# A change to a kernel

A Trainium2 kernel in raw Bass for eight cores. Each change is traced through the code before it is run; then its result is given, and at the end why.

## The inputs

From the reference program:

~~~python
kernel_name = 'mk_vit_tower_cls_d2_tok_img768_r4_a4e19a'
~~~

The reference program's inputs, by name, type and shape, before any split over the cores:

~~~text
x: float32 [16, 3, 128, 128]
cls_tok: float32 [1, 1, 192]
L0_tok_ln1_g: float32 [768]
L0_tok_ln1_b: float32 [768]
L0_tok_W: float32 [768, 192]
L0_tok_b: float32 [192]
L0_tok_ln2_g: float32 [192]
L0_tok_ln2_b: float32 [192]
L0_attn_Wq: float32 [192, 192]
L0_attn_Wk: float32 [192, 192]
L0_attn_Wv: float32 [192, 192]
L0_attn_Wo: float32 [192, 192]
L0_ffn_attn_q: float32 [4, 192, 768]
L0_ffn_attn_k: float32 [4, 192, 768]
L0_ffn_attn_v: float32 [4, 192, 768]
L0_ffn_attn_o: float32 [4, 768, 192]
L0_ffn_ffn_wi: float32 [4, 192, 768]
L0_ffn_ffn_wo: float32 [4, 768, 192]
L0_ffn_ln1: float32 [4, 192]
L0_ffn_ln2: float32 [4, 192]
L0_ffn_ln_f: float32 [192]
L0_ffn_rel_emb: float32 [32, 12]
L0_ffn_gate_w: float32 [2, 192, 8]
L0_ffn_moe_w1: float32 [2, 8, 192, 768]
L0_ffn_moe_w2: float32 [2, 8, 768, 192]
L1_attn_sc_token: float32 [1, 196, 192]
L1_attn_W_qkv: float32 [192, 576]
L1_attn_W_proj: float32 [192, 192]
L1_attn_b_proj: float32 [192]
L1_ffn_w_fc_sh: float32 [192, 192]
L1_ffn_w_proj_sh: float32 [192, 192]
L1_ffn_w1: float32 [8, 192, 192]
L1_ffn_w2: float32 [8, 192, 192]
L1_ffn_router_w: float32 [8, 192]
L1_ffn_balance_bias: float32 [8]
~~~

## The kernel

This version passes the check below. Parts that the changes do not touch are left out, as marked.

~~~python
import numpy as np
import concourse.bass as bass
from concourse import mybir
from contextlib import ExitStack
F32 = mybir.dt.float32
U32 = mybir.dt.uint32
ALU = mybir.AluOpType
ACT = mybir.ActivationFunctionType
AX = mybir.AxisListType
CORES = 8
ALL_IMAGES, SIDE, PATCH, COLORS = 16, 8, 16, 3
IMAGES = ALL_IMAGES // CORES
NP = SIDE * SIDE
N = NP + 1
T = IMAGES * N
D, D0, D1 = 192, 128, 64
PIX = PATCH * PATCH * COLORS
PJ = PIX // 128
HEADS, DH, DK = 12, 16, 64
HP = 32
HG = 128 // HP
NG = HEADS // HG
F, FC = 768, 6
FH = FC // 2
HB = HEADS // 2
LAYERS, E = 4, 8
EPS5, EPS6 = 1e-5, 1e-6
MOE_LAYERS = (1, 3)
SC = 196
SCH = SC // 2
KEYS = SC + N
KT = 3
NBUCKETS, MAX_DISTANCE = 32, 128
BK = 128 // NBUCKETS
BGROUPS = -(-N // BK)
BSPLIT = (0, (BGROUPS + 1) // 2, BGROUPS)
W = PJ * D
RING = 20
WARM_UP = 18
VEC = {}
# ... lines 41 to 46 left out
NVEC = _at
ENTRIES = [("tok", W), ("a_qv", 3 * D * 2), ("a_k", 2 * HP * HEADS), ("a_o", 2 * D)]
# ... lines 49 to 55 left out
LOADS = ["tok", "a_qv", "a_k"]
# ... lines 57 to 65 left out
A_O_PARTS = 5 * HG + HG
PARTS = {"a_qv": 3, "a_o": A_O_PARTS, "b_sc": 3, "b_o": 3, "shared": 8, **{f"pair{_p}": 3 for _p in range(E // 2)}}
OUTS = {name: k for k, name in enumerate(["a", *(f"{_m}{_l}" for _l in range(LAYERS) for _m in "of"), "b", "r"])}
ENTRY = {name: k for k, (name, _) in enumerate(ENTRIES)}
LOAD = {name: k for k, name in enumerate(LOADS)}
ARRIVED = {name: 16 * sum(PARTS.get(LOADS[j], 1) for j in range(k % RING, k + 1, RING)) for name, k in LOAD.items()}
HALVED = {name: k for k, name in enumerate([*(f"f{_l}" for _l in MOE_LAYERS), "r"])}
def bucket_one_hot():
    rel = np.arange(N - 1, -N, -1)
    nb, exact = NBUCKETS // 2, NBUCKETS // 4
    n = np.abs(rel)
    scale = np.float32(np.log(MAX_DISTANCE / exact))
    large = exact + (np.log(np.maximum(n, 1).astype(np.float32) / np.float32(exact)) / scale
                     * np.float32(nb - exact)).astype(np.int32)
    bucket = (rel > 0) * nb + np.where(n < exact, n, np.minimum(large, nb - 1))
    hot = (np.arange(NBUCKETS)[:, None] == bucket[None, :]).astype(np.float32)
    return np.concatenate([np.pad(hot, ((0, 0), (b, 0)))[:, :2 * N - 1] for b in range(BK)], 0)
def constants():
    p = np.arange(128)
    ident = p[:, None] == p[None, :]
    halves = p[:, None] % D1 == p[None, :] % D1
    causal = np.where(np.arange(N)[None, :] >= p[:, None], 1.0, 0.5)
    return np.concatenate([ident, halves, causal], 1).astype(np.float32)
def spreads():
    sel = np.zeros((E, E + E // 2, 128), np.float32)
    for e in range(E):
        sel[e, e] = 1
        sel[e, E + e // 2, e % 2 * D1:e % 2 * D1 + D1] = 1
    return sel.reshape(E, -1)
class Count:
    def __init__(self, sem, per, start=0):
        self.sem, self.per, self.start = sem, per, start
    def at(self, step, n):
        return self.start + step * self.per + n
def wait(eng, c, step, n):
    if c.at(step, n) > 0:
        eng.wait_ge(c.sem, c.at(step, n))
def vit_tower(nc, a, out):
    ctx = ExitStack()
    with ctx:
        def sb(name, shape, dt=F32):
            return ctx.enter_context(nc.sbuf_tensor(name, shape, dt))
        def sem(name):
            return ctx.enter_context(nc.semaphore(name))
        def count(name, per=1, start=0):
            return Count(sem(name), per, start)
# ... lines 112 to 114 left out
        ident, halves, causal = cst[:, 0:128], cst[:, 128:256], cst[0:N, 256:256 + N]
# ... lines 116 to 123 left out
        ln_rstd = sb("ln_rstd", [128, T])
# ... lines 125 to 154 left out
        rq = sb("rq", [N, IMAGES])
# ... lines 156 to 158 left out
        def part(p, *shape):
            n = int(np.prod(shape))
            x = big[0:p, cut[0]:cut[0] + n]
            cut[0] += n
            assert cut[0] <= big.shape[1], cut
            names = "abcd"[:len(shape)]
            return x.rearrange(f"p ({' '.join(names)}) -> p {' '.join(names)}",
                               **dict(zip(names, shape))) if len(shape) > 1 else x
        P = part(N, 2, IMAGES, HB * N)
        PT = part(128, 2, IMAGES, HB * N)
# ... lines 169 to 173 left out
        X = part(128, PIX)
# ... lines 175 to 198 left out
        bank = ctx.enter_context(nc.psum_tensor("bank", [128, 8, 512], F32))
        def vecs(name, k=0, n=1):
            return vec[:, VEC[name][0] + k:VEC[name][0] + k + n]
# ... lines 202 to 269 left out
        b_qkv = sem("b_qkv")
        b_rq = sem("b_rq")
        b_qa, b_qd, b_kd, b_vd = (sem(f"b_{x}") for x in ("qa", "qd", "kd", "vd"))
# ... lines 273 to 287 left out
        def over(x, n):
            return x.unsqueeze(1).broadcast_to([x.shape[0], n, x.shape[1]])
        def chunks(x, n):
            return x[:, 0:n * T].rearrange("p (j t) -> p j t", j=n)
        A_SCORES, A_Y, A_SUMS = (4, 0), (4, 6), (5, 7)
        UNITS = [(h, i) for h in range(2) for i in range(IMAGES)]
        VBANK = ((4, 5), (6, 7))
        V_DONE = ((v_act, 1), (v_act, 2), (v_dve, 1), (v_act, 3))
        BU = HB * IMAGES
        PAIRS = [(0, g, k) for k in range(2) for g in range(NG)] + [(1, g, k) for g in range(NG) for k in range(2)]
        AHEAD = 3
        SPREAD_BANKS = (6, 7, 2, 3)
        HIDDEN = [((p, k), (p + 1, k), (p + k, 2)) for p in range(0, E // 2, 2) for k in range(2)]
        GROUPS = [(i, g) for i in range(IMAGES) for g in range(NG)]
# ... lines 302 to 330 left out
        def undivided(u):
            return PAIRS[u][2] == 0
        def transposed_bank(u):
            return 6 if u < BU - AHEAD else 2 * (u % AHEAD)
        def heads_of(u):
            i, g, k = PAIRS[u]
            return [(g * HG + x, slice(x * HP, (x + 1) * HP)) for x in (k, k + 2)]
        def context(i, g0=0, g1=NG):
            return yT[:, g0:g1, i * N:(i + 1) * N], bank[:, 7, (i * NG + g0) * N:(i * NG + g1) * N].rearrange("p (g n) -> p g n", g=g1 - g0)
        NORMED = ((0, 0, NG), (1, 0, NG - 1), (1, NG - 1, NG))
        R_BANKS = (6, 1, 3)
# ... lines 342 to 348 left out
            def twice(x):
                return x[:, D0:D].unsqueeze(1).broadcast_to([x.shape[0], 2, D1])
            def two(x):
                return x.rearrange("p (r c) -> p r c", r=2)
# ... lines 353 to 409 left out
        NVECS = 32
        DENSE = 3
        def slot(e):
            return 2 * (e // 2 % 2) + e % 2
        def loaded(eng, name):
            k = LOAD[name]
            eng.wait_ge(s_w[k % RING], ARRIVED[name])
            return ring[:, k % RING, :]
        @block.gpsimd
        def _(pool):
# ... lines 420 to 441 left out
            def times_gain(gain, layer):
                for c in range(2):
                    pool.tensor_scalar(ug_next[:, c, :], uT[:, c, :], vecs(gain, 2 * layer + c), None,
                                       ALU.mult).then_inc(n_next.sem, 1)
# ... lines 446 to 455 left out
                def by_head(u, x, op):
                    h, i = UNITS[u]
                    p = P[:, h, i, :].rearrange("p (h k) -> p h k", h=HB)
                    return pool.tensor_tensor(p, p, x[:, i, h * HB:(h + 1) * HB].unsqueeze(2).broadcast_to([N, HB, N]), op)
                def subtracted(u):
                    wait(pool, p_max, layer, u + 1)
                    by_head(u, mx, ALU.add).then_inc(p_sub.sem, 1)
# ... lines 463 to 478 left out
            pool.wait_ge(c_mem, 6)
            pool.memset(v[:, :, 0:2 * HEADS * HP].rearrange("p i (h d) -> p i h d", d=HP)[:, :, :, DH:DH + 1], 1.0).then_inc(c_mem, 1)
            wait(pool, y_0, OUTS[f"f{LAYERS - 1}"], 1)
            pool.memset(bP[:, :, :, KEYS:], 0.0)
            pool.tensor_copy(pick.rearrange("p (x c) -> p x c", x=HG), ident[:, DH::HP].unsqueeze(2).broadcast_to([128, HG, HP])).then_inc(c_mem, 1)
            for k in range(2):
                i, g0, g1 = NORMED[k]
# ... lines 486 to 493 left out
        def _(act):
            act.dma_start(X[:, 0:PIX // 2], a["patches"][:, 0:PIX // 2]).then_inc(s_x[0], 16)
            steps = [0]
            def power_of(dst, src, power, bias, scale, signal):
                steps[0] += 1
                act.activation(dst, src, ACT.Ln, bias=bias, scale=scale).then_inc(a_step, 1)
                act.wait_ge(a_step, steps[0])
                act.activation(dst, dst, ACT.Exp, scale=power).then_inc(signal, 1)
            def inverse_root(dst, src, eps, signal, scale=1.0):
                power_of(dst, src, -0.5, eps[:, :], scale, signal.sem)
            act.wait_ge(c_eps, 3)
            def ready(function):
                act.activation(unused[:, :], eps5[:, :], function)
# ... lines 507 to 511 left out
            for j in range(3):
                act.activation(Xt[:, j, :], bank[:, 0, j * 128:(j + 1) * 128], ACT.Identity,
                               scale=vecs("ln1_g", j), bias=vecs("ln1_b", j)).then_inc(t_xa, 1)
            wait(act, t_var, 1, 1)
            inverse_root(rs[:, :], mv[:, 1:2], eps5, t_rs)
            act.wait_ge(t_yt, 1)
            act.activation(hT[:, 0, :].rearrange("p (i n) -> p i n", n=N)[:, :, 1:N],
                           bank[:, 3, 0:128].rearrange("p (i n) -> p i n", n=NP), ACT.Identity,
                           scale=vecs("ln2_g"), bias=vecs("ln2_b")).then_inc(t_ha, 1)
            for s in range(2):
                act.wait_ge(t_bias, s + 1)
                k0, k1 = BSPLIT[s] * BK, min(N, BSPLIT[s + 1] * BK)
                act.activation(bias[:, :, k0:k1], bank[0:N, s, 0:(k1 - k0) * HEADS].rearrange("p (k h) -> p h k", h=HEADS),
                               ACT.Copy).then_inc(t_bev, 1)
            def column_root(layer, eps, scale=1.0):
                wait(act, n_ms, layer, 2)
                inverse_root(rcol[:, :], bank[0:N, 5, 0:IMAGES], eps[0:N], n_rc, scale=scale)
            def ln_block(k):
                for c in range(2):
                    wait(act, l_xc, k, c + 1)
                    act.activation(sq[:, c, :], xc[:, c, :], ACT.Square).then_inc(l_sq.sem, 1)
                wait(act, l_var, k, 1)
                if k == 1:
                    inverse_root(rstd[:, :], bank[:, 7, 0:T], eps56, n_rs, scale=1.0 + EPS6)
                    column_root(0, eps56, scale=1.0 + EPS6)
                inverse_root(ln_rstd[:, :], bank[:, 7, 0:T], eps5, l_rs)
            def own_blocks(heads, src, signal):
                for h in heads:
                    r = slice(h * HP, (h + 1) * HP)
                    act.activation(qz[r, :, :, h * N:(h + 1) * N],
                                   src[r, 0:NG * T].rearrange("p (g i n) -> p g i n", g=NG, i=IMAGES),
                                   ACT.Copy).then_inc(signal, 1)
            ln_block(0)
            act.wait_ge(c_mem, 1)
            for i in range(IMAGES):
                act.wait_ge(a_s, i + 1)
                act.activation(aP[:, i].rearrange("p g (x q) -> p x g q", x=HG),
                               bank[0:N, A_SCORES[i]:A_SCORES[i] + HG, 0:NG * N].rearrange("p x (g q) -> p x g q", g=NG), ACT.Square,
                               scale=DH ** -0.5, bias=ones[0:N, 0:1]).then_inc(a_sqr, 1)
            for i in range(IMAGES):
                act.wait_ge(a_z, i + 1)
                power_of(aR[:, i, :], bank[:, A_SUMS[i], 0:NG * N], -1.0, 0.0, 1.0, a_r)
            ln_block(1)
            def t5_squares(layer, which):
                for c in range(2):
                    wait(act, n_u, *((layer, 1 + c) if which else (layer - 1, 3 + c)))
                    act.activation(sq[:, c, :], uT[:, c, :], ACT.Square).then_inc(n_sq.sem, 1)
            def t5_norm(layer, which):
                t5_squares(layer, which)
                t5_root(layer, which)
            def t5_root(layer, which):
                wait(act, n_ms, layer, 1 + 2 * which)
                inverse_root(rstd[:, :], bank[:, 6 if which else 7, 0:T], eps6, n_rs)
                if not which and layer < LAYERS:
                    column_root(layer, eps6)
            def exp(layer, u):
                h, i = UNITS[u]
                wait(act, p_sub, layer, u + 1)
                act.activation(P[:, h, i, :], P[:, h, i, :], ACT.Exp).then_inc(p_exp.sem, 1)
            for layer in range(LAYERS):
# ... lines 572 to 575 left out
                for h in range(2):
                    wait(act, q_full, layer, h + 1)
                    act.activation(qT[:, h * FH:(h + 1) * FH, :], chunks(bank[:, h], FH), ACT.Copy).then_inc(q_ev.sem, 1)
                def values(u):
                    h, i = UNITS[u]
                    wait(act, v_full, layer, 2 * i + h + 1)
                    act.activation(v[0:N, i, h * HB * DK:(h + 1) * HB * DK], bank[0:N, VBANK[h][i], 0:HB * DK], ACT.Copy,
                                   scale=rcol[:, i:i + 1]).then_inc(v_act.sem, 1)
                def inverse_sums(u):
                    wait(act, c_full, layer, u + 1)
                    power_of(cR[:, u, :], bank[:, 4 + u, FH * N:2 * FH * N], -1.0, 0.0, 1.0, c_inv.sem)
                wait(act, n_rc, layer, 1)
                for u in range(3):
                    exp(layer, u)
                values(0)
                exp(layer, 3)
                values(1)
                values(3)
                for u in range(4):
                    inverse_sums(u)
                if layer not in MOE_LAYERS:
                    t5_squares(layer, 1)
                    wait(act, f_up, layer, 1)
                    act.activation(hid[:, 0, 0:FH, :], chunks(bank[:, 4], FH), ACT.Relu).then_inc(f_ev0.sem, 1)
                    t5_root(layer, 1)
                else:
# ... lines 602 to 606 left out
                    def spread_weights(k):
                        n = min(3, E - 3 * k)
                        wait(act, g_bc, m, k + 1)
                        act.activation(cwb[:, 3 * k:3 * k + n, :], chunks(bank[:, 6 + k % 2], n), ACT.Copy).then_inc(g_bev.sem, 1)
                    for e in range(E):
                        for s in range(2):
                            wait(act, e_up, m, 2 * e + s + 1)
                            if e == 3:
                                wait(act, f_dn, m, 1)
                            elif e > 3:
                                wait(act, e_dn, m, e - 3)
                            act.activation(hid[:, slot(e), s * FH:(s + 1) * FH, :],
                                           chunks(bank[:, (0, 4)[e % 2] + s], FH), ACT.Gelu).then_inc(e_act.sem, 1)
                        if e != 1 and e < 4:
                            spread_weights(e and e - 1)
                    ready(ACT.Ln)
            t5_norm(LAYERS, 0)
            act.wait_ge(c_mem, 7)
            for g in range(NG):
                act.wait_ge(b_sc, 1)
                for i in range(IMAGES):
                    act.activation(kcat[:, g, i, 0:SC], bank[:, g, 0:SC], ACT.Copy).then_inc(b_sca, 1)
            ln_block(2)
            act.wait_ge(b_qkv, 2)
            own_blocks((0, 2), bank[:, 6], b_qa)
            act.wait_ge(b_qkv, 3)
            act.activation(rq[:, :], bank[0:N, 7, IMAGES * D:IMAGES * D + IMAGES], ACT.Copy, scale=DH ** -0.5).then_inc(b_rq, 1)
            act.wait_ge(b_rq, 1)
            def exps(u):
                i, s = u // HB, 2 * (u % HB)
                act.wait_ge(b_mx, u + 1)
                for k in range(2):
                    last = act.activation(bP[:, i, s + k, 0:KEYS], bank[0:N, 2 * (u % AHEAD) + k, 0:KEYS], ACT.Exp,
                                          scale=rq[:, i:i + 1] if undivided(u) else 1.0, bias=mx[:, i, s + k:s + k + 1])
                last.then_inc(b_ex, 1)
            def inverse(k):
                i, g0, g1 = NORMED[k]
                act.wait_ge(b_sum, k + 1)
                power_of(bR[:, g0:g1, i * N:(i + 1) * N], bank[:, R_BANKS[k], 0:(g1 - g0) * N].rearrange("p (g n) -> p g n", g=g1 - g0), -1.0, 0.0, 1.0, b_inv)
            for u in range(AHEAD):
                exps(u)
            for u in range(0, BU, 2):
                act.wait_ge(b_pt, u + 1)
                act.activation(bPT[:, 0].rearrange("p t n -> p (t n)"), bank[0:SCH, transposed_bank(u), 0:KT * 2 * N],
                               ACT.Copy).then_inc(b_pa, 1)
                for k in (u + AHEAD, u + AHEAD + 1):
                    if k < BU:
                        exps(k)
                if u == BU - 4:
                    inverse(0)
            inverse(1)
            inverse(2)
            for c in range(2):
                wait(act, l_xc, 3, c + 1)
                act.activation(sq[:, c, :], xc[:, c, :], ACT.Square).then_inc(l_sq.sem, 1)
            act.wait_ge(r_log, 1)
            power_of(rcol[:, :], bank[0:N, 5, 2 * IMAGES * E:2 * IMAGES * E + IMAGES], -0.5, eps5[0:N], 1.0, r_col)
            act.wait_ge(r_col, 1)
            for i in range(IMAGES):
                act.activation(lg[:, i, :], bank[0:N, 5, i * E:(i + 1) * E], ACT.Exp, scale=rcol[:, i:i + 1]).then_inc(r_exp, 1)
            wait(act, l_var, 3, 1)
            power_of(rstd[:, :], bank[:, 7, 0:T], -1.0, eps5[:, :], 1.0, r_rs)
            for p in range(E // 2 + 1):
                act.wait_ge(r_up, p + 1)
                n = 3 if p else 2
                act.activation(r2[:, p, 0:n, :], chunks(bank[:, p], n), ACT.Relu).then_inc(r_rel, 1)
                act.wait_ge(r_rel, p + 1)
                act.activation(r2[:, p, 0:n, :], r2[:, p, 0:n, :], ACT.Square).then_inc(r_sqr, 1)
        @block.vector
        def _(dve):
            steps = [0]
            def step(ins):
                steps[0] += 1
                ins.then_inc(v_step, 1)
                dve.wait_ge(v_step, steps[0])
# ... lines 682 to 710 left out
            def divided(layer):
                wait(dve, n_rs, layer, 2)
                wait(dve, n_ug, layer, 4)
                for c in range(2):
                    dve.tensor_tensor(xn[:, c, :], ug[:, c, :], rstd[:, :], ALU.mult).then_inc(g_xn.sem, 1)
            def ln_block(k, meanwhile=None):
                wait(dve, l_mean, k, 1)
                for c in range(2):
                    dve.tensor_tensor(xc[:, c, :], hT[:, c, :], bank[:, 6, 0:T], ALU.subtract).then_inc(l_xc.sem, 1)
                if meanwhile:
                    meanwhile()
                if k == 1:
                    wait(dve, l_xc, k, 2)
                    for c in range(2):
                        dve.tensor_scalar(ug[:, c, :], xc[:, c, :], vecs("t5_ln1", c), None, ALU.mult).then_inc(n_ug.sem, 1)
                wait(dve, l_rs, k, 1)
                dve.tensor_tensor(uT[:, :, :], xc[:, :, :], over(ln_rstd[:, :], 2), ALU.mult).then_inc(l_done.sem, 1)
            def copy_halves(name, b):
                wait(dve, y_half, HALVED[name], 1)
                dve.tensor_copy(half_y[:, :], bank[:, b + 1, 0:T]).then_inc(y_copy.sem, 1)
# ... lines 731 to 733 left out
            dve.wait_ge(a_k, 1)
            dve.tensor_tensor(k3, chunks(bank[:, 1], NG), over(ln_rstd[:, :], NG), ALU.mult).then_inc(a_kd, 1)
            dve.wait_ge(a_q, 1)
            dve.tensor_tensor(q3.rearrange("p (g t) -> p g t", g=NG), chunks(bank[:, 0], NG), over(ln_rstd[:, :], NG),
                              ALU.mult).then_inc(a_qr, 1)
            dve.wait_ge(a_v, 1)
            dve.wait_ge(c_mem, 3)
            dve.tensor_copy(vp[:, :, :, 0:DH], bank[0:N, 2, 0:IMAGES * D].rearrange("p (i h d) -> p i h d", i=IMAGES, h=HEADS)
                            ).then_inc(a_vd, 1)
            for i in range(IMAGES):
# ... lines 744 to 762 left out
                def add():
                    dve.tensor_tensor(uT[:, c, :], uT[:, c, :], src, ALU.add).then_inc(n_u.sem, 1)
# ... lines 765 to 774 left out
            def biased(layer, u):
                h, i = UNITS[u]
                wait(dve, s_full, layer, u + 1)
                dve.scalar_tensor_tensor(P[:, h, i, :], bank[0:N, u, 0:HB * N], rcol[:, i:i + 1],
                                         bias[:, h * HB:(h + 1) * HB, :].rearrange("p h k -> p (h k)"),
                                         ALU.mult, ALU.add).then_inc(p_add.sem, 1)
            def largest(layer, u):
                h, i = UNITS[u]
                wait(dve, p_add, layer, u + 1)
                dve.tensor_reduce(mx[:, i, h * HB:(h + 1) * HB], P[:, h, i, :].rearrange("p (h k) -> p h k", h=HB), AX.X, ALU.max,
                                  negate=True).then_inc(p_max.sem, 1)
            def best_two(src, found=None):
                for i in range(IMAGES):
                    last = dve.max(top[:, i, :], src[:, i, :])
                step(last)
                if found:
                    found()
                for i in range(IMAGES):
                    last = dve.max_index(idx[:, i, :], top[:, i, :], src[:, i, :])
                step(last)
                step(dve.tensor_copy(idf[:, :, :], idx[:, :, :]))
            def one_hot(i, place, then, op, dst):
                if place:
                    return dve.tensor_scalar(dst[:, i, :], iot[:, i, :], idf[:, i, 1:2], then, ALU.is_equal, op)
                return dve.scalar_tensor_tensor(dst[:, i, :], iot[:, i, :], idf[:, i, 0:1], then, ALU.is_equal, op)
            dve.wait_ge(t_bev, 2)
            for layer in range(LAYERS):
# ... lines 802 to 809 left out
                def transposed(u):
                    h, i = UNITS[u]
                    wait(dve, pt_full, layer, u + 1)
                    dve.tensor_copy(PT[0:N, h, i, :], bank[0:N, u, 0:HB * N]).then_inc(pt_ev.sem, 1)
                def contexts(u):
                    h, i = UNITS[u]
                    wait(dve, c_inv, layer, u + 1)
                    dve.tensor_tensor(cT[:, h * FH:(h + 1) * FH, i * N:(i + 1) * N],
                                      bank[:, 4 + u, 0:FH * N].rearrange("p (j n) -> p j n", j=FH),
                                      cR[:, u, :].rearrange("p (j n) -> p j n", j=FH), ALU.mult).then_inc(c_ev.sem, 1)
                for u in range(4):
                    biased(layer, u)
                    largest(layer, u)
                transposed(0)
                transposed(1)
# ... lines 825 to 882 left out
            def shared_values():
                dve.wait_ge(b_sc, 2)
                dve.tensor_copy(vsp[:, :, :, 0:DH], bank[0:SCH, 5, 0:2 * D].rearrange("p (j h d) -> p j h d", j=2, h=HEADS)
                                ).then_inc(b_scd, 1)
            ln_block(2, shared_values)
            dve.wait_ge(b_qkv, 1)
            def by_token(r):
                x = ln_rstd[r, :].rearrange("p (i n) -> p i n", i=IMAGES).unsqueeze(1)
                return x.broadcast_to([x.shape[0], NG, IMAGES, N])
            dve.tensor_tensor(kcat[:, :, :, SC:KEYS], bank[:, 4, 0:NG * T].rearrange("p (g i n) -> p g i n", g=NG, i=IMAGES),
                              by_token(slice(0, 128)), ALU.mult).then_inc(b_kd, 1)
            dve.wait_ge(b_qkv, 2)
            for h in (1, 3):
                r = slice(h * HP, (h + 1) * HP)
                dve.scalar_tensor_tensor(qz[r, :, :, h * N:(h + 1) * N],
                                         bank[r, 6, 0:NG * T].rearrange("p (g i n) -> p g i n", g=NG, i=IMAGES), DH ** -0.5,
                                         by_token(slice(h * HP, (h + 1) * HP)), ALU.mult, ALU.mult).then_inc(b_qd, 1)
            def largest(u):
                i, s = u // HB, 2 * (u % HB)
                dve.wait_ge(b_s, u + 1)
                b0 = 2 * (u % AHEAD)
                m = mx[:, i, s:s + 2]
                last = dve.tensor_reduce(m, bank[0:N, b0:b0 + 2, 0:KEYS], AX.X, ALU.max, negate=True)
                if undivided(u):
                    step(last)
                    dve.wait_ge(b_rq, 1)
                    last = dve.tensor_scalar(m, m, rq[:, i:i + 1], None, ALU.mult)
                last.then_inc(b_mx, 1)
            def raw(k):
                dve.wait_ge(b_y, (HB, 2 * HB - 2)[k])
                dve.tensor_copy(*context(*NORMED[k])).then_inc(b_raw, 1)
            largest(0)
            dve.wait_ge(b_qkv, 3)
            dve.tensor_copy(vp[:, :, :, 0:DH], bank[0:N, 7, 0:IMAGES * D].rearrange("p (i h d) -> p i h d", i=IMAGES, h=HEADS)
                            ).then_inc(b_vd, 1)
            for u in range(1, AHEAD):
                largest(u)
            for u in range(BU):
                if u + AHEAD < BU:
                    largest(u + AHEAD)
                if u % 2:
                    if u == BU - 1:
                        raw(1)
                    dve.wait_ge(b_pt, u + 1)
                    dve.tensor_copy(bPT[:, 1].rearrange("p t n -> p (t n)"), bank[0:SCH, transposed_bank(u), 0:KT * 2 * N]).then_inc(b_pd, 1)
                if u == HB:
                    raw(0)
            i, g0, g1 = NORMED[2]
            dve.wait_ge(b_y, BU)
            dve.wait_ge(b_inv, 3)
            y, x = context(i, g0, g1)
            dve.tensor_tensor(y, x, bR[:, g0:g1, i * N:(i + 1) * N], ALU.mult).then_inc(b_end, 1)
            for c in range(2):
                wait(dve, (y_0, y_1)[c], OUTS["b"], 1)
                dve.scalar_tensor_tensor(hT[:, c, :], bank[:, c, 0:T], vecs("b_proj", c), hT[:, c, :],
                                         ALU.add, ALU.add).then_inc(b_res, 1)
            dve.wait_ge(b_res, 2)
            wait(dve, l_mean, 3, 1)
            for c in range(2):
                dve.tensor_tensor(xc[:, c, :], hT[:, c, :], bank[:, 6, 0:T], ALU.subtract).then_inc(l_xc.sem, 1)
            dve.wait_ge(r_exp, IMAGES)
            step(dve.tensor_scalar(lg[:, :, :], lg[:, :, :], 1.0, None, ALU.add))
            step(dve.reciprocal(lg[:, :, :], lg[:, :, :]))
            step(dve.tensor_tensor(cw, lg[:, :, :], over(vecs("balance", 0, E)[0:N], IMAGES), ALU.add))
# ... lines 947 to 970 left out
        def _(pe):
            def mm(dst, lhs, rhs, start, stop):
                return pe.matmul(dst, lhs, rhs, start=start, stop=stop)
            def both_chunks(dst, w0, w1, x, start=True, stop=True):
                mm(dst, w0, x[:, 0, :], start, False)
                return mm(dst, w1, x[0:D1, 1, :], False, stop)
            def chunk1(b, terms, start=True, stop=True, at=0):
                for j, (w, x) in enumerate(terms):
                    half = (at + j) % 2
                    r = slice(half * D1, (half + 1) * D1)
                    last = mm(bank[r, b + 1, 0:T], w[:, D0:D], x, start and j < 2, stop and j >= len(terms) - 2)
                return last
            def chunk0(b, terms, start=True, stop=True):
                for j, (w, x) in enumerate(terms):
                    last = mm(bank[:, b, 0:T], w[:, 0:D0], x, start and j == 0, stop and j == len(terms) - 1)
                return last
            def add_halves(name, b):
                wait(pe, y_copy, HALVED[name], 1)
                mm(bank[:, b + 1, 0:T], halves, half_y[:, :], True, True).then_inc(y_1.sem, 1)
            def whole(b, w, x, at, n):
                for j in range(at, at + n):
                    last = mm(bank[:, b, 0:T], w[:, j * 128:(j + 1) * 128], x[:, j, :], j == 0, j == FC - 1)
                return last
            def back(name, b, w, x, n):
                for c, y in enumerate((y_0, y_1)):
                    for k in range(n):
                        at = (2 * k + c) * D0
                        last = mm(bank[:, b + c, 0:T], w[:, at:at + D0], x[:, k, :], k == 0, k == n - 1)
                    last.then_inc(y.sem, 1)
            def blocks(w, x, n):
                return [(w[:, j * D:(j + 1) * D], x[:, j, :]) for j in range(n)]
            def moments(b, x):
                mm(bank[:, b, 0:T], mean_of[:, :], x[:, 0, :], True, False)
                return mm(bank[:, b, 0:T], mean_half[:, :], x[:, 1, :], False, True)
            def column_moments(layer):
                for i in range(IMAGES):
                    n, dst = slice(i * N, (i + 1) * N), bank[0:N, 5, i:i + 1]
                    mm(dst, sq[:, 0, n], mean_of[:, 0:1], True, False)
                    last = mm(dst, sq[:, 1, n], mean_half[:, 0:1], False, True)
                last.then_inc(n_ms.sem, 1)
            def keep_warm(n, b):
                for k in range(n):
                    mm(bank[:, b, 0:128], mean_of[:, :], mean_of[:, :], True, True)
            pe.wait_ge(c_mean, 2)
            keep_warm(WARM_UP, 7)
            pe.wait_ge(s_vec, NVECS)
            for s in range(2):
                pe.wait_ge(t_xn, s + 1)
                for c in range(3):
                    j = 3 * s + c
                    last = pe.transpose(bank[:, s, c * 128:(c + 1) * 128], Xn[:, j * 128:(j + 1) * 128], ident)
                last.then_inc(t_tr, 1)
            w = loaded(pe, "tok")
            mm(bank[:, 2, 0:D], ident, vecs("tok_b", 0, D), True, False)
            for j in range(PJ):
                if j < 3:
# ... lines 1027 to 1032 left out
            for s in range(2):
# ... lines 1034 to 1037 left out
                last.then_inc(t_bias, 1)
            keep_warm(4, 5)
            pe.wait_ge(t_yn, 2)
            for c in range(2):
                last = pe.transpose(bank[:, 3 + c, 0:128], yn[:, c * 128:(c + 1) * 128], ident)
            last.then_inc(t_yt, 1)
            keep_warm(3, 5)
            def ln_mean(k):
                moments(6, hT).then_inc(l_mean.sem, 1)
            def ln_var(k):
                wait(pe, l_sq, k, 2)
                moments(7, sq).then_inc(l_var.sem, 1)
            pe.wait_ge(c_cls, 2)
            pe.wait_ge(t_ha, 1)
            pe.wait_ge(t_hd, 1)
            ln_mean(0)
            keep_warm(3, 5)
            def keys_and_queries(bk, wk, bq, wq, x, norm, signals):
                n = HEADS * HP
                for g in range(NG):
                    mm(bank[:, bk, g * T:(g + 1) * T], wk[:, g * 128:(g + 1) * 128], x[:, 0, :], g == 0, False)
                ln_var(norm)
                for g in range(NG):
                    mm(bank[:, bq, g * T:(g + 1) * T], wq[:, g * 128:(g + 1) * 128], x[:, 0, :], g == 0, False)
                for g in range(NG):
                    at, end = slice(n + g * 128, n + (g + 1) * 128), g == NG - 1
                    last_k = mm(bank[:, bk, g * T:(g + 1) * T], wk[0:D1, at], x[0:D1, 1, :], False, end)
                    last_q = mm(bank[:, bq, g * T:(g + 1) * T], wq[D1:128, at], x[D1:128, 1, :], False, end)
                last_k.then_inc(signals[0], 1)
                last_q.then_inc(signals[1], 1)
            def values(b, w):
                for i in range(IMAGES):
                    dst, n = bank[0:N, b, i * D:(i + 1) * D], slice(i * N, (i + 1) * N)
                    mm(dst, uT[:, 0, n], w[:, 0:D], True, False)
                    last = mm(dst, uT[:, 1, n], w[:, D:2 * D], False, True)
                return last
            w, wk = loaded(pe, "a_qv"), loaded(pe, "a_k")
            wait(pe, l_xc, 0, 2)
            pe.wait_ge(t_bev, 2)
            keys_and_queries(1, wk, 0, w, xc, 0, (a_k, a_q))
            wait(pe, l_done, 0, 1)
            values(2, w[:, 2 * HEADS * HP:]).then_inc(a_v, 1)
            pe.wait_ge(a_qr, 1)
            pe.wait_ge(a_kd, 1)
            for i in range(IMAGES):
                if i:
                    pe.wait_ge(a_vd, 1)
                for g in range(NG):
                    for x in range(HG):
                        r = slice(x * HP, (x + 1) * HP)
# ... lines 1088 to 1090 left out
            pe.wait_ge(a_sqr, 1)
            keep_warm(4, 7)
            for i in range(IMAGES):
                pe.wait_ge(a_p, i + 1)
# ... lines 1095 to 1101 left out
                last.then_inc(a_y, 1)
                keep_warm(3 - i, (7, 3)[i])
            w = loaded(pe, "a_o")
            keep_warm(4, 3)
            pe.wait_ge(a_yd, IMAGES)
            back("a", 0, w, ayT, NG)
            keep_warm(3, 3)
            pe.wait_ge(a_res, 2)
            ln_mean(1)
            keep_warm(5, 3)
            def project0(w, x, b, s, among=None):
                for j in range(FH):
                    if among and j == 1:
                        among()
                    k = s * FH + j
                    mm(bank[:, b, j * T:(j + 1) * T], w[:, k * 128:(k + 1) * 128], x[:, 0, :], j == 0, False)
            def project1_both(w, x, b, signal):
                for j in range(FH):
                    for s in range(2):
                        r = slice(s * D1, (s + 1) * D1)
                        last = mm(bank[:, b + s, j * T:(j + 1) * T], w[r, F + j * 128:F + (j + 1) * 128], x[r, 1, :],
                                  False, j == FH - 1)
                        if j == FH - 1:
                            last.then_inc(signal.sem, 1)
            def squares(layer, which):
                if layer or which:
                    wait(pe, n_sq, layer, 2 * which + 2)
                    moments(6 if which else 7, sq).then_inc(n_ms.sem, 1)
                else:
                    ln_var(1)
            def transposed(layer, u):
                h, i = UNITS[u]
                wait(pe, p_exp, layer, u + 1)
                for k in range(HB):
                    last = pe.transpose(bank[0:N, u, k * N:(k + 1) * N], P[:, h, i, k * N:(k + 1) * N], ident[0:N, 0:N])
                last.then_inc(pt_full.sem, 1)
            def contexts(layer, u):
# ... lines 1139 to 1151 left out
            def scores(layer, h, part):
                if part:
                    wait(pe, s_part, layer, 2 * h + 2)
                for j in range(FH):
                    for i in range(IMAGES):
                        k, n = (part + i) % 2, slice(i * N, (i + 1) * N)
                        r, x = slice(k * DK, (k + 1) * DK), 2 * j + k
                        last = mm(bank[0:N, 2 * h + i, x * N:(x + 1) * N], qT[r, h * FH + j, n], kT[r, h * FH + j, n], True, True)
                        if j == FH - 1:
                            last.then_inc((s_full if part else s_part).sem, 1)
            for layer in range(LAYERS):
# ... lines 1163 to 1177 left out
                def values0(h, i):
                    mm(bank[0:N, VBANK[h][i], 0:F // 2], ug[:, 0, i * N:(i + 1) * N], wv[:, h * F // 2:(h + 1) * F // 2],
                       True, False)
                def values1(i):
                    for h in range(2):
                        r = slice(h * D1, (h + 1) * D1)
                        mm(bank[0:N, VBANK[h][i], 0:F // 2], ug[r, 1, i * N:(i + 1) * N], wv[r, F:F + F // 2],
                           False, True).then_inc(v_full.sem, 1)
# ... lines 1186 to 1209 left out
                def both_ev(n):
                    wait(pe, c_ev, layer, n)
# ... lines 1212 to 1237 left out
                def gates():
                    wait(pe, g_xn, m, 2)
                    for i in range(IMAGES):
                        n = slice(i * N, (i + 1) * N)
                        g = vecs("gate", m * 2 * E, 2 * E)
                        mm(bank[0:N, 6, i * E:(i + 1) * E], xn[:, 0, n], g[:, 0:E], True, False)
                        last = mm(bank[0:N, 6, i * E:(i + 1) * E], xn[:, 1, n], g[:, E:2 * E], False, True)
                    last.then_inc(g_log.sem, 1)
# ... lines 1246 to 1259 left out
                def two_down(g):
                    pair = [(e, blocks(loaded(pe, f"w2_{layer}_{e}"), hid[:, slot(e)], FC), e == E - 1)
                            for e in (2 * g, 2 * g + 1)]
                    for e, terms, end in pair:
                        wait(pe, e_muld, m, e + 1)
                        wait(pe, e_mulp, m, e + 1)
                        last = chunk1(2, terms, start=False, stop=end)
                        if end:
                            last.then_inc(y_half.sem, 1)
                    for e, terms, end in pair:
                        last = chunk0(2, terms, start=False, stop=end)
                        last.then_inc((y_0 if end else e_dn).sem, 1)
                two_up(0)
                wait(pe, g_cw, m, 1)
                for i in range(IMAGES):
                    last = pe.transpose(bank[:, 6, 256 + i * N:256 + (i + 1) * N], cw_wide[:, i, :], ident[0:N, 0:N])
                last.then_inc(g_cwt.sem, 1)
                wait(pe, f_ev0, layer, 1)
# ... lines 1278 to 1284 left out
                def spread(k):
                    if k == 2:
                        wait(pe, g_bev, m, 1)
                    n = min(3, E - 3 * k)
                    for j in range(n):
                        e = 3 * k + j
                        last = mm(bank[:, 6 + k % 2, j * T:(j + 1) * T], sel[:, e * 128:(e + 1) * 128], cwT[:, :], True, True)
                    last.then_inc(g_bc.sem, 1)
# ... lines 1293 to 1304 left out
            wk = loaded(pe, "b_k")
            sc, wv = w[:, 0:2 * SC], w[:, 2 * SC:]
            n = HEADS * HP
            for g in range(NG):
                mm(bank[:, g, 0:SC], wk[:, g * 128:(g + 1) * 128], sc[:, 0:SC], True, False)
            for g in range(NG):
                r = slice(g % 2 * D1, (g % 2 + 1) * D1)
                last = mm(bank[:, g, 0:SC], wk[r, n + g * 128:n + (g + 1) * 128], sc[r, SC:2 * SC], False, True)
            last.then_inc(b_sc, 1)
            def shared_values(j):
                dst, s = bank[0:SCH, 5, j * D:(j + 1) * D], slice(j * SCH, (j + 1) * SCH)
                mm(dst, sc[:, 0:SC][:, s], wv[:, 0:D], True, False)
                return mm(dst, sc[:, SC:2 * SC][:, s], wv[:, D:2 * D], False, True)
            shared_values(0)
            pe.wait_ge(f_res, 2)
            ln_mean(2)
            shared_values(1).then_inc(b_sc, 1)
            wait(pe, l_xc, 2, 2)
            keys_and_queries(4, wk, 6, loaded(pe, "b_q"), xc, 2, (b_qkv, b_qkv))
            wait(pe, l_done, 2, 1)
            for i in range(IMAGES):
                mm(bank[0:N, 7, IMAGES * D + i:IMAGES * D + i + 1], ln_rstd[:, i * N:(i + 1) * N], ident[:, 0:1], True, True)
            values(7, wv).then_inc(b_qkv, 1)
            def b_scores(u):
                i, g, k = PAIRS[u]
                if u >= AHEAD:
                    pe.wait_ge(b_ex, u - AHEAD + 1)
                for j in range(2):
                    r, x = slice(j * D1, (j + 1) * D1), k + 2 * j
                    last = mm(bank[0:N, 2 * (u % AHEAD) + j, 0:KEYS], qz[r, g, i, x * N:(x + 1) * N], kcat[r, g, i, :], True, True)
                last.then_inc(b_s, 1)
            def rows_evicted(u):
                pe.wait_ge((b_pa, b_pd)[u % 2], u // 2 + 1)
            def b_transposed(u):
                i, s = u // HB, 2 * (u % HB)
                if 0 < u < BU - AHEAD:
                    rows_evicted(u - 1)
                pe.wait_ge(b_ex, u + 1)
                for t in range(KT):
                    for x in range(2):
                        k = (2 * t + x) * N
                        last = pe.transpose(bank[0:SCH, transposed_bank(u), k:k + N], bP[:, i, s + x, t * SCH:(t + 1) * SCH], ident[0:N, 0:N])
                last.then_inc(b_pt, 1)
            def probabilities(u, t):
                rows = SCH if t < 2 else N
                return rows, [(h, r, bPT[0:rows, u % 2, t, j * N:(j + 1) * N]) for j, (h, r) in enumerate(heads_of(u))]
            def b_sums(u):
                rows_evicted(u)
                for t in range(KT):
                    rows, terms = probabilities(u, t)
                    for h, r, p in terms:
                        last = mm(bank[r, R_BANKS[2], 0:N], ones[0:rows, 0:HP], p, t == 0, t == KT - 1)
                return last
            def b_values(u):
                i, g, _ = PAIRS[u]
                rows_evicted(u)
                if u == HB:
                    pe.wait_ge(b_raw, 1)
                at = (i * NG + g) * N
                for t in range(KT):
                    rows, terms = probabilities(u, t)
                    for h, r, p in terms:
                        last = mm(bank[r, 7, at:at + N], vsp[:, t, h, :] if t < 2 else vz[0:N, i, h, :], p, t == 0, t == KT - 1)
                last.then_inc(b_y, 1)
            def b_totals(k):
                i, g0, g1 = NORMED[k]
                pe.wait_ge(b_raw, k + 1)
                mm(bank[:, R_BANKS[k], 0:(g1 - g0) * N], pick, context(i, g0, g1)[0], True, True).then_inc(b_sum, 1)
            pe.wait_ge(b_sca, NG * IMAGES)
            pe.wait_ge(b_scd, 1)
            pe.wait_ge(c_mem, 8)
            pe.wait_ge(b_kd, 1)
            pe.wait_ge(b_qa, 2)
            for u in range(AHEAD):
                b_scores(u)
            for u in range(BU + 1):
                if u + AHEAD < BU:
                    if u == 0:
                        pe.wait_ge(b_qd, 2)
                    b_scores(u + AHEAD)
                if u == 1:
                    pe.wait_ge(b_vd, 1)
                if u < BU:
                    b_transposed(u)
                if u == BU - 1:
                    b_totals(1)
                if u >= BU - 1:
                    last = b_sums(u - 1)
                    if u == BU:
                        last.then_inc(b_sum, 1)
                if u >= 1:
                    b_values(u - 1)
                if u == BU - AHEAD:
                    b_totals(0)
            w = loaded(pe, "b_o")
            pe.wait_ge(b_nrm, 2)
            y = (y_0, y_1)
            for k in range(NG):
                if k == NG - 1:
                    pe.wait_ge(b_end, 1)
                for c in range(2):
                    at = (2 * k + c) * D0
                    last = mm(bank[:, c, 0:T], w[:, at:at + D0], yT[:, k, :], k == 0, k == NG - 1)
                    if k == NG - 1:
                        last.then_inc(y[c].sem, 1)
            keep_warm(3, 4)
            pe.wait_ge(b_res, 2)
            ln_mean(3)
            keep_warm(4, 4)
            wait(pe, l_xc, 3, 2)
            w = loaded(pe, "shared")
            for k in range(2):
                for j in range(2):
                    last = mm(bank[:, 0, j * T:(j + 1) * T], w[:, (2 * k + j) * D0:(2 * k + j + 1) * D0], xc[:, k, :],
                              k == 0 and j == 0, k == 1 and j == 1)
            last.then_inc(r_up, 1)
            pe.wait_ge(c_cls, 5)
# ... lines 1422 to 1451 left out
            for i in range(IMAGES):
                last = pe.transpose(bank[:, 5, 256 + i * N:256 + (i + 1) * N], cw_wide[:, i, :], ident[0:N, 0:N])
            last.then_inc(r_cwt, 1)
            pe.wait_ge(r_cws, 1)
            for j in range(3):
                for q, of in enumerate(HIDDEN):
                    if q >= 2 and j == 0:
                        pe.wait_ge(r_rel, q + 1)
                    p, part = of[j]
# ... lines 1461 to 1478 left out
def _chunked(x):
    return np.concatenate([x[:D0], np.concatenate([x[D0:], x[D0:]], 0)], 1)
def _padded(x):
    y = np.zeros((x.shape[0], HEADS, HP), x.dtype)
    y[:, :, :DH] = x.reshape(x.shape[0], HEADS, DH)
    return y.reshape(x.shape[0], HEADS * HP)
def _up(x):
    return np.concatenate([x[:D0], np.concatenate([x[D0:, :F // 2], x[D0:, F // 2:]], 0)], 1)
def _down(x):
    return x.reshape(-1, 128, x.shape[1]).transpose(1, 0, 2).reshape(128, -1)
def _diagonal(x, n):
    r, c = x.shape
    y = np.zeros((n, r, n, c), x.dtype)
    for k in range(n):
        y[k, :, k, :] = x
    return y.reshape(n * r, n * c)
def kernel(**inputs):
# ... lines 1496 to 1542 left out
    a = {n: nc.dram_tensor(f"in_{n}", v.shape, F32, kind="ExternalInput").ap() for n, v in arrays.items()}
    a["patches"] = nc.dram_tensor("in_patches", patches.shape[1:], F32, kind="ExternalInput").ap()
    out = nc.dram_tensor("out_T", (D, T), F32, kind="ExternalOutput").ap()
# ... lines 1546 to 1551 left out
~~~

## The check

Each version is built for the chip and then run in the instruction-level simulator with its race detector on. The run must end, and the outputs must be finite and agree with the reference within bounds. A version can fail by a data race, a semaphore race, a deadlock, NaN or inf, wrong values, a read of memory that it has not written, or a refusal by the build. The simulator fills memory that was never written with NaN and refuses most reads of bytes that still belong to an earlier tile.

## Change 1, to the kernel above

~~~diff
--- before.py
+++ after.py
@@ -643,17 +643,16 @@
                 i, g0, g1 = NORMED[k]
                 act.wait_ge(b_sum, k + 1)
                 power_of(bR[:, g0:g1, i * N:(i + 1) * N], bank[:, R_BANKS[k], 0:(g1 - g0) * N].rearrange("p (g n) -> p g n", g=g1 - g0), -1.0, 0.0, 1.0, b_inv)
-            for u in range(AHEAD):
-                exps(u)
+            exps(0)
             for u in range(0, BU, 2):
+                exps(u + 1)
+                if u == BU - 2:
+                    inverse(0)
                 act.wait_ge(b_pt, u + 1)
                 act.activation(bPT[:, 0].rearrange("p t n -> p (t n)"), bank[0:SCH, transposed_bank(u), 0:KT * 2 * N],
                                ACT.Copy).then_inc(b_pa, 1)
-                for k in (u + AHEAD, u + AHEAD + 1):
-                    if k < BU:
-                        exps(k)
-                if u == BU - 4:
-                    inverse(0)
+                if u + 2 < BU:
+                    exps(u + 2)
             inverse(1)
             inverse(2)
             for c in range(2):
@@ -911,20 +910,21 @@
             def raw(k):
                 dve.wait_ge(b_y, (HB, 2 * HB - 2)[k])
                 dve.tensor_copy(*context(*NORMED[k])).then_inc(b_raw, 1)
-            largest(0)
-            dve.wait_ge(b_qkv, 3)
+            for u in range(AHEAD):
+                largest(u)
+            dve.wait_ge(b_qkv, 4)
             dve.tensor_copy(vp[:, :, :, 0:DH], bank[0:N, 7, 0:IMAGES * D].rearrange("p (i h d) -> p i h d", i=IMAGES, h=HEADS)
                             ).then_inc(b_vd, 1)
-            for u in range(1, AHEAD):
-                largest(u)
             for u in range(BU):
-                if u + AHEAD < BU:
+                if u + AHEAD < BU and not u % 2:
                     largest(u + AHEAD)
                 if u % 2:
                     if u == BU - 1:
                         raw(1)
                     dve.wait_ge(b_pt, u + 1)
                     dve.tensor_copy(bPT[:, 1].rearrange("p t n -> p (t n)"), bank[0:SCH, transposed_bank(u), 0:KT * 2 * N]).then_inc(b_pd, 1)
+                    if u + AHEAD < BU:
+                        largest(u + AHEAD)
                 if u == HB:
                     raw(0)
             i, g0, g1 = NORMED[2]
@@ -1065,8 +1065,8 @@
                     last_q = mm(bank[:, bq, g * T:(g + 1) * T], wq[D1:128, at], x[D1:128, 1, :], False, end)
                 last_k.then_inc(signals[0], 1)
                 last_q.then_inc(signals[1], 1)
-            def values(b, w):
-                for i in range(IMAGES):
+            def values(b, w, images=range(IMAGES)):
+                for i in images:
                     dst, n = bank[0:N, b, i * D:(i + 1) * D], slice(i * N, (i + 1) * N)
                     mm(dst, uT[:, 0, n], w[:, 0:D], True, False)
                     last = mm(dst, uT[:, 1, n], w[:, D:2 * D], False, True)
@@ -1323,8 +1323,9 @@
             keys_and_queries(4, wk, 6, loaded(pe, "b_q"), xc, 2, (b_qkv, b_qkv))
             wait(pe, l_done, 2, 1)
             for i in range(IMAGES):
-                mm(bank[0:N, 7, IMAGES * D + i:IMAGES * D + i + 1], ln_rstd[:, i * N:(i + 1) * N], ident[:, 0:1], True, True)
-            values(7, wv).then_inc(b_qkv, 1)
+                last = mm(bank[0:N, 7, IMAGES * D + i:IMAGES * D + i + 1], ln_rstd[:, i * N:(i + 1) * N], ident[:, 0:1], True, True)
+            last.then_inc(b_qkv, 1)
+            values(7, wv, (0,))
             def b_scores(u):
                 i, g, k = PAIRS[u]
                 if u >= AHEAD:
@@ -1377,14 +1378,16 @@
             pe.wait_ge(b_qa, 2)
             for u in range(AHEAD):
                 b_scores(u)
+            values(7, wv, (1,)).then_inc(b_qkv, 1)
+            pe.wait_ge(b_qd, 2)
+            keep_warm(2, 6)
+            b_transposed(0)
             for u in range(BU + 1):
                 if u + AHEAD < BU:
-                    if u == 0:
-                        pe.wait_ge(b_qd, 2)
                     b_scores(u + AHEAD)
                 if u == 1:
                     pe.wait_ge(b_vd, 1)
-                if u < BU:
+                if 0 < u < BU:
                     b_transposed(u)
                 if u == BU - 1:
                     b_totals(1)
~~~

### Trace

1. The diff in order.
 - ACT: `exps(0)` alone, then per even u `exps(u + 1)`, the bPT[:, 0] eviction, `exps(u + 2)`. `inverse(0)` moves to u == BU - 2. Touches b_mx, b_ex, b_pt, b_pa, b_sum, score banks 0-5, bank 6.
 - DVE: `largest(0..2)` first, then `wait_ge(b_qkv, 4)` and the vp copy from bank 7. In the loop, odd u defers `largest(u + 3)` behind the b_pd copy.
 - PE `values` gains `images`.
 - PE: the last column matmul into bank 7, columns 384 and 385, now carries the third b_qkv increment. `values(7, wv, (0,))` follows with none.
 - PE: after b_scores(0..2), `values(7, wv, (1,))` increments b_qkv to 4. Then b_qd, `keep_warm(2, 6)`, b_transposed(0), and a loop that skips b_transposed at u = 0.

2. Constants: IMAGES 2, N 65, T 130, D 192, HB 6, BU 12, NG 3, AHEAD 3, KEYS 261. Image i's values occupy bank 7 columns 192i to 192i+191, rows 0 to 64. The rstd columns are 384 and 385.

3. Are the b_qkv counts right? keys_and_queries gives 1 and 2, the last column matmul 3, image 1's values 4. Matmuls finish in program order, so 3 means both columns are complete and 4 means both images are. The vp copy at 4 sees complete data. The counts close.

4. Does the start flag of image 1's matmul damage image 0? It clears written-bits over bank 7, not data. Image 0's group has already ended with its chunk-1 matmul, and image 1 restarts at its own columns. The values survive, as do the two rstd columns.

5. Who uses bank 7 after b_qkv reaches 3? ACT does `act.wait_ge(b_qkv, 3)` and then `act.activation(rq[:, :], bank[0:N, 7, IMAGES * D:IMAGES * D + IMAGES], ACT.Copy, ...)`, a read of bank 7, rows 0-64. PE's next instructions after the matmul that raises b_qkv to 3 are `mm(dst, uT[:, 0, n], w[:, 0:D], True, False)` and its partner, into bank 7, rows 0-64, columns 0-191. PE makes no wait between them. Columns are disjoint, but the Trainium skill's PSUM page states the conflict per bank and 32-partition quadrant, whatever the columns: a PE write beside a ScalarE read collides. Quadrants 0, 1 and 2 are shared here.

6. Could another wait order them? ACT cannot read before b_qkv 3, and nothing holds PE's image 0 matmuls until b_rq. Could ACT be later than them always? ACT has own_blocks (0, 2) first, which may delay it, but no semaphore says image 0's matmuls have ended when the read starts. ACT may already be waiting: its two blocks need only b_qkv 2, and PE waits `wait(pe, l_done, 2, 1)` before the column matmuls. So neither order is enforced. The pair is unordered.

7. Does the same hold for image 1? Before it PE waits for b_qa 2, raised by own_blocks, which precedes the rq read on ACT. b_scores(0..2) wait for no b_ex since u < AHEAD. No wait on b_rq, b_mx or b_ex precedes `values(7, wv, (1,))`. So this write of bank 7 is also unordered with the rq read. Before the change the only increment to 3 sat on the last values matmul, and all PE writes to bank 7 up to b_values(0) preceded the read.

8. Does the DVE read of bank 7 collide with ACT's? `largest(0)` is undivided (k = 0) and contains `dve.wait_ge(b_rq, 1)`, so the vp copy follows the rq read. PE's next write of bank 7 is b_values(0) at loop u = 1, after `pe.wait_ge(b_vd, 1)`. These close.

9. `keep_warm(2, 6)`: bank 6 holds queries read by ACT (b_qa 2) and DVE (b_qd 2). Both are waited for before it. The transposes that follow overwrite its columns in PE order. Clean.

10. Does the new score order deadlock? First trips: ACT exps(0) needs b_mx 1, which needs b_s 1 and b_rq 1; exps(1) needs b_mx 2. PE b_transposed(0) needs b_ex 1, giving b_pt 1; ACT evicts to b_pa 1 and does exps(2). DVE's b_qkv 4 comes from PE after b_scores(2), with no b_ex needed. b_scores(3) needs b_ex 1 and DVE largest(3) comes at u = 0. At DVE u = 1 the wait is b_pt 2, needing b_ex 2 and b_pa 1; both arrive without largest(4). ACT u = 2: exps(3), then b_pt 3, where PE needs b_ex 3 and b_pd 1. All come.

11. Middle and last trips. Middle, u = 6: ACT exps(7) needs b_mx 8. largest(7) follows the DVE's b_pd at u = 4's odd neighbour, DVE u = 4 being even: u + 3 = 7 is issued there at once. For odd u = 5, largest(8) follows b_pt 6, which needs b_ex 6, already given. Last, u = 10: exps(11) needs b_mx 12, from DVE u = 8. inverse(0) needs b_sum 1, from b_totals(0) at PE u = 9, which needs b_raw 1 from DVE u = 6. PE does not need b_pa 6 before that. No cycle.

12. Is bPT[:, 0] overwritten early? ACT's eviction for u waits for b_pt u+1, and b_values(u - 2) precedes b_transposed(u) in PE order. For 9 to 11 the transposes enter banks 0, 2 and 4 after b_ex 10, 11 and 12. b_totals(0) enters bank 6 after b_values(8), hence after transposed(8) was evicted. Closed.

13. Pool's share of the normalisation is left out; its waits on b_raw and b_inv are not judged.

14. Weighing: the counts, the pipeline and bank 6 hold. The fault is PE writing bank 7 while ACT may read rq's columns there, because b_qkv's third increment moved ahead of the values matmuls. It is met before any score is normalised. The data in the columns is complete, so no other failure precedes it. The forecast is a bank conflict between unordered accesses.

Verdict before the run: it fails with a data race (chance of passing: 9 in 100).

### Result

The version failed with a data race.

~~~text
PsumBankConflict: PSUM bank conflict (core 0): Activation READ(bank) and the earlier PE WRITE(bank) both use PSUM bank 7, partitions 0-31, and nothing orders them: the earlier instruction is PE instruction #1235 and engine Activation is only synchronized with PE instructions through #1233.
Prior Instruction I-2971 :  PE Matmult out=[dt.float32@bank_set+3584:[[4096, 65], [1, 192]]] in=[dt.float32@ring_set+7496:[[23040, 128], [1, 192]], dt.float32@uT_set+130:[[260, 128], [1, 65]]] start_tensor_calc=False stop_tensor_calc=True tile_size=(128, 128) tile_position=(0, 0) 
Current Instruction I-789 : ACT Activation out=[dt.float32@rq_set:[[2, 65], [1, 2]]] in=[dt.float32@bank_set+3968:[[4096, 65], [1, 2]], 0, 0.25, 0] func=ActivationFunctionType.Copy  update:S[b_rq]++1
  Fi
~~~

## Trying a fix

Steps 5 to 7 found it: the message's Activation READ is the `rq` copy, and PE #1235, ending image 0's values in bank 7, lies beyond #1233, the last matmul ACT knows of. PE must wait for `b_rq` 1 before image 0, which covers image 1 too.

~~~diff
--- before.py
+++ after.py
@@ -1326,4 +1326,5 @@
                 last = mm(bank[0:N, 7, IMAGES * D + i:IMAGES * D + i + 1], ln_rstd[:, i * N:(i + 1) * N], ident[:, 0:1], True, True)
             last.then_inc(b_qkv, 1)
+            pe.wait_ge(b_rq, 1)
             values(7, wv, (0,))
             def b_scores(u):
~~~

The `rq` read needs only `b_qkv` 3 and ACT's earlier work, all available before the new PE wait, so no cycle forms. Both images' values then follow that read in bank 7, and the DVE copy still waits for `b_qkv` 4. Scores, evictions and bank 6 recount cleanly. The remaining risk is a fault hidden behind the first, chiefly in Pool's left-out normalisation or the release of the weights' ring slot. Chance of passing: 88 in 100.

The patched version passed the check.

The pass confirms that one `pe.wait_ge(b_rq, 1)` orders the read of `rq`'s columns against both images' values in the simulator; the patched version was not run on a chip. It cures the fault and keeps the change's split and new order. It gives up the overlap of image 0's matmuls with ACT's read, and `b_scores(0)` to `b_scores(2)`, which do not touch bank 7, now follow that read too. No other printed place needs mending.

## Why change 1 failed

The deciding rule is in the Trainium skill's PSUM page: two engines must not use one bank and quadrant at once, even at disjoint columns. In the original kernel the third `b_qkv` increment sat on the last values matmul, so ACT's read followed every matmul of that group.

A chip would be exposed too: overlapping accesses raise PSUM_COLLISION and can corrupt the scales. That overlap was not run.

The trace in hindsight. Steps 5 and 6 decided it, and both hold. Step 7's second pair, image 1's matmuls against the same read, was unordered as well; the failing run stopped before showing it. The patched version orders both pairs, since PE waits for `b_rq` before image 0's matmuls and image 1's come later in PE's order. The pass settles, for the simulator, the doubts closed in steps 9 to 12 about bank 6, the new ACT and DVE order and reuse of `bPT`. Step 13 left Pool's normalisation unjudged because its lines are left out; the passing run met no fault there.

To carry over. When a semaphore increment is moved to an earlier matmul so that a reader starts sooner, list every matmul that follows it into the reader's PSUM bank and quadrants, disjoint columns included, and see that the first of them is ordered after the read, with a wait of its own where no other wait gives that order. If the result moves to another bank instead, check that bank's next writer against the reader too.
